# A change to a kernel

A Trainium2 kernel in raw Bass. Each change is traced through the code before it is run; then its result is given, and at the end why.

## The inputs

From the reference program:

~~~python
kernel_name = 'mk_adj_preln_d2_adj_r2_9f16a1'
~~~

The reference program's inputs, by name, type and shape:

~~~text
x: float32 [2048, 512]
adj: float32 [2048, 2048]
L0_gnn_W_seq: float32 [512, 512]
L0_gnn_a1: float32 [32]
L0_gnn_a2: float32 [32]
L0_gnn_W_out: float32 [512, 512]
L0_gnn_b_out: float32 [512]
L1_gnn_W_q: float32 [512, 512]
L1_gnn_b_q: float32 [512]
L1_gnn_W_k: float32 [512, 512]
L1_gnn_b_k: float32 [512]
L1_gnn_W_v: float32 [512, 512]
L1_gnn_b_v: float32 [512]
~~~

## The kernel

This version passes the check below. Parts that the changes do not touch are left out, as marked.

~~~python
from contextlib import ExitStack
import concourse.bass as bass
from concourse import mybir
ALU = mybir.AluOpType
ACT = mybir.ActivationFunctionType
AX_X = mybir.AxisListType.X
F32 = mybir.dt.float32
I32 = mybir.dt.int32
U32 = mybir.dt.uint32
BF16 = mybir.dt.bfloat16
P = 128
N = 2048
D = 512
T = N // P
C = D // P
H = 16
DH = D // H
SX = D + 2 * H
# ... lines 19 to 21 left out
SCALE = float(D) ** -0.5
AR = 4
XR = 6
SG = D + H
TOP = 8
SLOT_TILES = [15, 11, 6, 3, 2, 1, 1, 1]
LONE_RANK = 13 * P + P // 2
# ... lines 29 to 41 stand in the diff
PAD = LONE * P - LN
SIGNS = 12
DX = D + 1
HALF = D // 2 + 1
W2 = 2 * (DH + 1)
SHARED = max(2 * T * 3 * W2 + T * LONE * P, RING * SG + 3 * D)
PAY = TOP + 2 + H
CAPS = [N + 1.0] + [float(P * SLOT_TILES[TOP - 1 - c]) for c in range(1, TOP)]
MASKS = 5 + TOP
NBAD = TOP + 1 + 2 * T + T * TOP
# ... lines 52 to 54 left out
def build(nc, x, adj, w_seq_d, a1_d, a2_d, w_out_d, b_out_d, wq_d, bq_d, wk_d, bk_d, wv_d, bv_d, out):
    ctx = ExitStack()
    with ctx:
        def sb(name, shape, dt=F32, stack=ctx):
            return stack.enter_context(nc.sbuf_tensor(name, shape, dt))
# ... lines 60 to 62 left out
        bank = [psum[:, i, :] for i in range(8)]
# ... lines 64 to 67 left out
        ident = sb("ident", [P, P])
# ... lines 69 to 71 left out
        w_qk = sb("w_qk", [P, C, DX])
        wv_t = sb("wv_t", [P, C, D])
# ... lines 74 to 79 left out
        bias_rows = sb("bias_rows", [P, 3, DX], BF16)
        ones_b = sb("ones_b", [P, P], BF16)
# ... lines 82 to 138 left out
        before = sb("before", [P, P], stack=first)
# ... lines 140 to 158 left out
        with block:
# ... lines 160 to 189 left out
            def _(pool):
# ... lines 191 to 209 left out
                def step(ins):
                    n[0] += 1
                    ins.then_inc(pool_step, 1)
                    pool.wait_ge(pool_step, n[0])
# ... lines 214 to 267 left out
                s1 = seq_all[:, :, D + H:SX]
# ... lines 269 to 368 left out
                def step(ins):
                    n[0] += 1
                    ins.then_inc(dve_step, 1)
                    dve.wait_ge(dve_step, n[0])
# ... lines 373 to 439 left out
            def _(pe):
# ... lines 441 to 493 left out
                pe.matmul(bank[7][:, 0:P], count_b[:, :].to_broadcast([P, P]), before_b[:, :], start=False, stop=True).then_inc(place_mm, 1)
                pe.wait_ge(running, 1)
                pe.wait_ge(hT_done, T)
                pe.transpose(bank[0][0:H, 0:P], max_h[:, :], ident[:, :]).then_inc(max_tr, 1)
# ... lines 498 to 508 left out
def sparse_layers(nc, v):
# ... lines 510 to 516 left out
    with ctx:
        def sb(name, shape, dt=F32, stack=ctx):
            return stack.enter_context(nc.sbuf_tensor("s_" + name, shape, dt))
# ... lines 520 to 523 left out
            def step(ins):
                n[0] += 1
                ins.then_inc(s, 1)
                eng.wait_ge(s, n[0])
            return step
        own = tab[:, :, TOP:TOP + 1]
        s1_rank = tab[:, :, TOP + 2:].bitcast(F32)
        degree = tab[:, :, TOP + 1].bitcast(F32)
        x1 = sb("x1", [P, T, D])
        lone = sb("lone", [P, LONE, D])
        valid = sb("valid", [P, T, TOP])
        pen = sb("pen", [P, T, TOP])
        has = sb("has", [P, T])
        has_not = sb("has_not", [P, T])
# ... lines 538 to 541 left out
        hot_set, s1_mm, s1_copied, prep_step, fac_ready, fac_exp, tot_mm = (
            sem(k) for k in "hot_set s1_mm s1_copied prep_step fac_ready fac_exp tot_mm".split())
        bc_done, sign_done, twos_done, pad_set, r1_done, r2_done, mm_done, evac_done = (
            sem(k) for k in "bc_done sign_done twos_done pad_set r1_done r2_done mm_done evac_done".split())
# ... lines 546 to 555 left out
        ev = x1[:, T // 2:T, :].rearrange("p t n -> p (t n)")[:, 0:H * LONE * W2].rearrange("p (h k w) -> p h k w", h=H, k=LONE)
        rec = sb("rec", [P, H, LONE, 1], stack=lone_ctx)
        at = 0
        late = carve(RING * SG).rearrange("p (s n) -> p s n", n=SG)
        spare = [carve(D) for _ in range(3)]
        assert at <= SHARED
        h_acc = spare[2]
        e = [bout_bc[:, :], u_bias_bc[:, 0:D]]
        early = sb("early", [P, EARLY, SG], stack=lone_ctx)
        sc = sb("sc", [P, NSLOT, H], stack=lone_ctx)
        top = sb("top", [P, T, H], stack=lone_ctx)
        st6, mv2, ve, rs, nm = (sb(k, [P, 2, w], stack=lone_ctx) for k, w in (("st6", 6), ("mv2", 2), ("ve", 1), ("rs", 1), ("nm", 1)))
        flat = w_seq[:, :, :].rearrange("p c n -> p (c n)")
        hid = [flat[:, H * W2:H * W2 + D], flat[:, H * W2 + D:H * W2 + 2 * D], spare[0], spare[1]]
        hidT = hT[:, 0, :]
# ... lines 571 to 590 stand in the diff
        h1_tr, h1T_done, u_done, u_copied, elu_in, summed, lone_done = (
            sem(k) for k in "h1_tr h1T_done u_done u_copied elu_in summed lone_done".split())
        h1_stored = [sem(f"h1_stored{i}") for i in range(2)]
        x_late = [sem(f"x_late{t}") for t in range(T // 2)]
        x1_stored, h_sum_mm = sem("x1_stored"), sem("h_sum_mm")
        z_ready, z_exp, agg_ready, a_tr, aT_done, o_done, o_ready, dot_done, base_ready, sums_ready, weights_ready, none_set = (
            sem(k) for k in "z_ready z_exp agg_ready a_tr aT_done o_done o_ready dot_done base_ready sums_ready weights_ready none_set".split())
        out_stored = [sem(f"out_stored{i}") for i in range(4)]
        z, zq, zp = (hT[:, 1, k * T * TOP:(k + 1) * T * TOP].rearrange("p (t s) -> p t s", t=T) for k in range(3))
        zc, zm, e0, den, z_t = (hT[:, 1, 3 * T * TOP + k * T:3 * T * TOP + (k + 1) * T] for k in range(5))
# ... lines 601 to 603 left out
        hb = [h_t[:, 0, :], h_t[:, 1, :], spare[0], spare[1]]
        o_t = [lone[:, 0, :], lone[:, 1, :], lone[:, 2, :], bv_bc[:, :]]
        aT = [hidT, e[0]]
# ... lines 607 to 609 left out
        PARTS = [(0, 4), (5, 2), (7, 2), (9, 3), (12, 4)]
# ... lines 611 to 625 left out
        with block:
            @block.vector
            def _(dve):
                step = chain(dve, prep_step)
                def split_two(n):
# ... lines 631 to 637 left out
                    dve.tensor_tensor(split[i][:, :, 1, :], split[i][:, :, 0, :], top_half(split[i][:, :, 0, :]),
                                      ALU.subtract).then_inc(r1_done, 1)
# ... lines 640 to 646 left out
                def evacuate(n):
                    i = n % 2
                    dve.wait_ge(mm_done, n + 1)
                    dve.tensor_reduce(ev[:, n, :, :], acc(i)[:, :, 0:3 * W2].rearrange("p b (k w) -> p b w k", k=3),
                                      AX_X, ALU.add).then_inc(evac_done, 1)
# ... lines 652 to 661 left out
                def tables():
                    dve.wait_ge(tab_loaded, 48)
                    step(dve.tensor_tensor(a_fac[:, :, :], s1_rank[:, LONE0:LONE0 + LONE, :],
                                           s2_max[:, :].unsqueeze(1).to_broadcast([P, LONE, H]), ALU.add))
                    step(dve.tensor_scalar(c_fac[:, :, :], a_fac[:, :, :], ALPHA - 1.0, 0.0, ALU.mult, ALU.min))
                    dve.tensor_scalar(a_fac[:, :, :], a_fac[:, :, :], 1.0 - ALPHA, 0.0, ALU.mult, ALU.min).then_inc(fac_ready, 1)
                    step(dve.tensor_tensor(valid[:, :, :], degree.unsqueeze(2).to_broadcast([P, T, TOP]),
                                           slot_no[:, :].unsqueeze(1).to_broadcast([P, T, TOP]), ALU.is_gt))
                    dve.tensor_scalar(pen[:, :, :], valid[:, :, :], 1.0, FAR, ALU.subtract, ALU.mult)
# ... lines 671 to 728 stand in the diff
                    step(dve.bn_aggr(mv2[:, b, :], st6[:, b, :]))
                    if t >= 2:
                        dve.wait_ge(rstd_ready, t - 1)
                    dve.tensor_scalar(ve[:, b, :], mv2[:, b, 1:2], EPS, None, ALU.add).then_inc(var_ready, 1)
                def norm_bias(t):
# ... lines 734 to 737 left out
                    dve.scalar_tensor_tensor(nm[:, b, :], mv2[:, b, 0:1], -1.0, rs[:, b, :], ALU.mult, ALU.mult).then_inc(ln_ready, 1)
                def accumulate(t):
# ... lines 740 to 742 left out
                    else:
                        dve.wait_ge(summed, t)
                        dve.tensor_tensor(h_acc[:, :], h_acc[:, :], h_t[:, t % 2, :], ALU.add).then_inc(summed, 1)
                def lone_rows(k):
# ... lines 747 to 753 left out
                    step(dve.tensor_tensor(up, up, down, ALU.add))
                    if k == 0:
                        step(dve.tensor_scalar(up[:, :, DH:DH + 1], up[:, :, DH:DH + 1], TINY, None, ALU.max))
                    step(dve.reciprocal(rec[:, :, k, :], up[:, :, DH:DH + 1]))
                    dve.tensor_tensor(lone[:, k, :].rearrange("p (h d) -> p h d", d=DH), up[:, :, 0:DH],
                                      rec[:, :, k, :].to_broadcast([P, H, DH]), ALU.mult).then_inc(lone_done, 1)
                    dve.wait_ge(lone_done, k + 1)
                for n in range(1, H):
                    split_two(n)
                    twos(n)
                    evacuate(n - 1)
# ... lines 765 to 780 stand in the diff
                    if 0 <= k - 2 < T:
                        accumulate(k - 2)
                    if k - 1 < T:
# ... lines 784 to 805 stand in the diff
                    t0, n = PARTS[g]
# ... lines 807 to 812 stand in the diff
                    step(dve.tensor_tensor(zz, zz, qq, ALU.add))
                    step(dve.tensor_reduce(m, zz, AX_X, ALU.max))
                    step(dve.tensor_scalar(m, m, NONE, None, ALU.max))
                    dve.tensor_tensor(zz, zz, bc(zm, t0, n), ALU.subtract).then_inc(z_ready, 1)
                def normalise1(g):
                    t0, n = PARTS[g]
                    zz, qq = z[:, t0:t0 + n, :], zq[:, t0:t0 + n, :]
                    d, e_, t_ = (a[:, t0:t0 + n] for a in (den, e0, z_t))
                    dve.wait_ge(z_exp, g + 1)
                    dve.tensor_tensor(t_, e_, others[:, t0:t0 + n], ALU.mult)
# ... lines 823 to 826 left out
                    dve.tensor_tensor(e_, e_, d, ALU.mult).then_inc(weights_ready, 1)
                    step(dve.tensor_tensor(zz, zz, qq, ALU.subtract))
                    step(dve.tensor_tensor(zz, zz, bc(den, t0, n), ALU.mult))
                def aggregate1(t):
                    h = hb[t % 4]
                    dve.wait_ge(base_ready, t + 1)
                    for s in range(SLOTS[t]):
                        last = dve.scalar_tensor_tensor(h, row(FIRST_SLOT[t] + s), z[:, t, s:s + 1], h, ALU.mult, ALU.add)
                        if s < SLOTS[t] - 1:
                            step(last)
                        else:
                            last.then_inc(agg_ready, 1)
                dve.memset(none[:, :], NONE).then_inc(none_set, 1)
# ... lines 840 to 848 stand in the diff
                    aggregate1(t)
                for g in range(1, len(PARTS)):
                    t0, n = PARTS[g]
                    if g > 1:
                        for t in range(PARTS[g - 1][0], t0 - 1):
                            aggregate1(t)
                    scores1(g)
                    if g > 1:
                        aggregate1(t0 - 1)
# ... lines 858 to 861 left out
            def _(act):
                act.wait_ge(s1_mm, 1)
                act.activation(s1t, bank[0][0:3 * H, 0:LN], ACT.Copy).then_inc(s1_copied, 1)
# ... lines 865 to 872 left out
                    last.then_inc(sign_done, 1)
                act.wait_ge(fac_ready, 1)
# ... lines 875 to 895 stand in the diff
                for k in range(T + 1):
                    if k < T:
                        act.wait_ge(hid_tr, k + 1)
# ... lines 899 to 921 stand in the diff
                            act.wait_ge(x1_ready, k - 1)
# ... lines 923 to 933 stand in the diff
                    if SLOTS[t]:
                        act.activation(hb[t % 4], h_sum, ACT.Copy, scale=e0[:, t:t + 1]).then_inc(base_ready, 1)
                    else:
                        act.activation(hb[t % 4], h_sum, ACT.Copy, scale=1.0 / N).then_inc(base_ready, 1)
                def exp_scores1(g):
                    t0, n = PARTS[g]
                    act.wait_ge(z_ready, g + 1)
                    act.activation(z[:, t0:t0 + n, :], z[:, t0:t0 + n, :], ACT.Exp)
                    act.activation(e0[:, t0:t0 + n], zm[:, t0:t0 + n], ACT.Exp, bias=none[:, :], scale=-1.0).then_inc(z_exp, 1)
                    act.wait_ge(weights_ready, g + 1)
                def output(t):
# ... lines 945 to 951 stand in the diff
                    act.wait_ge(h1_stored[i], T // 2 * 16)
                exp_scores1(0)
                base_of(0)
                base_of(1)
                for k in range(T):
# ... lines 957 to 959 left out
                    act.activation(aT[k % 2], bank[k % 2], ACT.Copy).then_inc(aT_done, 1)
                    if k + 2 < T:
                        if k + 2 in first_of:
                            exp_scores1(first_of[k + 2])
# ... lines 964 to 969 stand in the diff
                sp.wait_ge(rec_stored, T * 16)
                ranked = record_dram.rearrange("(t p) c -> p t c", p=P)
                sp.dma_start(tab[:, 0:FULL, :], ranked[:, ORDER[0]:T, :]).then_inc(tab_loaded, 16)
                sp.dma_start(tab[:, FULL:T:2, :], ranked[:, 0:6, :]).then_inc(tab_loaded, 16)
                sp.dma_start(tab[:, FULL + 1:T:2, :], ranked[:, 6:11, :]).then_inc(tab_loaded, 16)
            @block.gpsimd
            def _(pool):
                def scatter(lo, hi):
                    for t in range(lo, hi):
                        pool.indirect_dma_start(record_dram[:, :], bass.IndirectOffsetOnAxis(rank[:, t:t + 1], 0),
                                                tab[:, t, :], None).then_inc(rec_stored, 16)
                def early_x(t):
                    pool.indirect_dma_start(x1[:, t, :], None, x[:, :],
                                            bass.IndirectOffsetOnAxis(own[:, t, :], 0)).then_inc(x_got, 16)
                def early_row(slot):
                    t = max(k for k in range(FULL + 1) if FIRST_SLOT[k] <= slot and SLOTS[k])
                    pool.indirect_dma_start(early[:, slot, :], None, seq_dram[:, :],
                                            bass.IndirectOffsetOnAxis(tab[:, t, slot - FIRST_SLOT[t]:slot - FIRST_SLOT[t] + 1], 0)).then_inc(got[t], 16)
                scatter(0, 5)
                for n in range(H):
                    i = n % 2
                    pool.wait_ge(r1_done, n + 1)
                    pool.tensor_tensor(split[i][:, :, 2, :], split[i][:, :, 1, :], top_half(split[i][:, :, 1, :]),
                                       ALU.subtract).then_inc(r2_done, 1)
# ... lines 994 to 997 left out
                    if n >= 6:
                        for k in range(2 * (n - 6), 2 * (n - 5)):
                            if k < EARLY:
# ... lines 1001 to 1015 stand in the diff
                        pool.wait_ge(h1_done, t - 1)
# ... lines 1017 to 1028 stand in the diff
                def gather1(t):
                    for s in range(SLOTS[t]):
                        pool.indirect_dma_start(row(FIRST_SLOT[t] + s), None, h1_dram[:, :],
                                                bass.IndirectOffsetOnAxis(tab[:, t, s:s + 1], 0)).then_inc(got[t], 16)
                def put(t):
# ... lines 1034 to 1040 stand in the diff
                    pool.wait_ge(h1_stored[i], T // 2 * 16)
                for t in range(9):
                    gather1(t)
# ... lines 1044 to 1050 left out
            def _(pe):
# ... lines 1052 to 1064 left out
                for n in range(H):
# ... lines 1066 to 1071 left out
                    if n >= 2:
                        pe.wait_ge(evac_done, n - 1)
                    for j in range(T):
                        rhs = top_half(split[i][:, j:j + 1, :, :].rearrange("p t k w -> p t (k w)"))
                        for k in range(LONE):
                            last = pe.matmul(acc(i)[:, k, 0:3 * W2], ind[i][:, j, k * P:(k + 1) * P],
# ... lines 1078 to 1088 stand in the diff
                    if k >= 2:
                        pe.wait_ge(x1_ready, k - 1)
                    pe.matmul(bank[2 + k % 2], ones_b[:, :], bias_rows[:, 0, 0:D], start=True, stop=False)
                    for c in range(C):
                        last = pe.matmul(bank[2 + k % 2], hidT[:, c * P:(c + 1) * P], w_out[:, c, :],
                                         start=False, stop=(c == C - 1))
                    last.then_inc(proj_done, 1)
# ... lines 1096 to 1141 stand in the diff
                    else:
                        pe.wait_ge(base_ready, k + 1)
# ... lines 1144 to 1164 stand in the diff
                transposes1(0)
                for k in range(1, T):
                    if k in first_of:
                        products(k - 1)
                        transposes1(k)
# ... lines 1170 to 1175 stand in the diff
    ctx = ExitStack()
    (x, adj, out, bank, ident, ones, seq_all, w_out, w_qk, wv_t, bout_bc, bv_bc, u_bias_bc, s2t_dram,
     h_t, hT) = (v[k] for k in (
        "x adj out bank ident ones seq_all w_out w_qk wv_t bout_bc bv_bc u_bias_bc s2t_dram h_t hT").split())
    with ctx:
# ... lines 1181 to 1185 left out
        h1T = sb("d_h1T", [P, C, N])
# ... lines 1187 to 1192 left out
        hid, xt, y, e = sb("d_hid", [P, D]), sb("d_x", [P, D]), sb("d_y", [P, D]), sb("d_e", [P, D])
# ... lines 1194 to 1206 left out
        hidT_tr, hidT_done, proj_done, y_ready, elu_exp, ln_ready, h1_done, h1_tr, h1T_done, x1_stored, x1_ready = (
            sem(s) for s in "hidT_tr hidT_done proj_done y_ready elu_exp ln_ready h1_done h1_tr h1T_done x1_stored x1_ready".split())
# ... lines 1209 to 1212 left out
        u_done, u_copied, z_done, z_ready, p_done, p_tr, pT_done, agg_done, agg_ready, aT_tr, aT_done, o_done, o_ready = (
            sem(s) for s in "u_done u_copied z_done z_ready p_done p_tr pT_done agg_done agg_ready aT_tr aT_done o_done o_ready".split())
# ... lines 1215 to 1241 left out
        with block:
# ... lines 1243 to 1248 left out
            def _(sp):
                with sp.Fori(0, T) as t:
                    sp.dma_start(adj_t[:, :], adj[bass.ds(t * P, P), :]).then_inc(adj_loaded, 16)
                    sp.dma_start(xt[:, :], x[bass.ds(t * P, P), :]).then_inc(x_loaded, 16)
                    with sp.Fori(0, H) as h:
                        k = t * H + h
                        sp.wait_ge(pv_done, k + 1)
                        sp.dma_start(s2_bc[:, :], s2t_dram[bass.ds(h, 1), :].rearrange("a n -> (a n)").partition_broadcast(P)).then_inc(s2_loaded, 16)
                    sp.wait_ge(h1_done, t + 1)
                    sp.dma_start(x1_dram[bass.ds(t * P, P), :], y[:, :]).then_inc(x1_stored, 16)
# ... lines 1259 to 1261 left out
            def dve_tail(dve, t):
# ... lines 1263 to 1265 left out
                dve.tensor_tensor(y[:, :], bank[4][:, :], bout_bc[:, :], ALU.add).then_inc(tail_step, 1)
                dve.wait_ge(tail_step, at + 1)
                dve.tensor_scalar(e[:, :], y[:, :], 0.0, None, ALU.min).then_inc(y_ready, 1)
                dve.scalar_tensor_tensor(y[:, :], y[:, :], 0.0, xt[:, :], ALU.max, ALU.add).then_inc(tail_step, 1)
                dve.wait_ge(tail_step, at + 2)
                dve.wait_ge(elu_exp, t + 1)
                dve.scalar_tensor_tensor(y[:, :], e[:, :], -1.0, y[:, :], ALU.add, ALU.add).then_inc(tail_step, 1)
# ... lines 1273 to 1278 left out
                dve.tensor_scalar(small[:, 5:6], mv2[:, 1:2], EPS, None, ALU.add).then_inc(var_ready, 1)
                dve.wait_ge(rstd_ready, t + 1)
                dve.scalar_tensor_tensor(small[:, 4:5], mv2[:, 0:1], -1.0, small[:, 3:4], ALU.mult, ALU.mult).then_inc(ln_ready, 1)
# ... lines 1282 to 1285 left out
            def _(dve):
                with dve.Fori(0, T) as t:
                    dve.wait_ge(adj_loaded, t * 16 + 16)
                    dve.tensor_scalar(adj_t[:, :], adj_t[:, :], 1.0, MASK, ALU.subtract, ALU.mult).then_inc(pen_ready, 1)
                    dve.wait_ge(pen_ready, t + 1)
                    dve.memset(v["gate"][:, :], 0.0)
                    with dve.Fori(0, H) as h:
# ... lines 1293 to 1295 left out
                        dve.tensor_scalar(s2_bc[:, :], s2_bc[:, :], seq_all[:, :, :].rearrange("p t n -> p (t n)")[:, bass.ds(t * SX + h + (D + H), 1)],
                                          None, ALU.add).then_inc(dve_step, 1)
                        dve.wait_ge(dve_step, at + 1)
                        dve.scalar_tensor_tensor(z[:, :], s2_bc[:, :], ALPHA, s2_bc[:, :], ALU.mult, ALU.max).then_inc(dve_step, 1)
# ... lines 1300 to 1472 left out
~~~

## The check

Each version is built for the chip and then run in the instruction-level simulator with its race detector on. The run must end, and the outputs must be finite and agree with the reference within bounds. A version can fail by a data race, a semaphore race, a deadlock, NaN or inf, wrong values, a read of memory that it has not written, or a refusal by the build. The simulator fills memory that was never written with NaN and refuses most reads of bytes that still belong to an earlier tile.

## Change 1, to the kernel above

~~~diff
--- before.py
+++ after.py
@@ -29,13 +29,22 @@
 ORDER = [11, 12, 13, 14, 15, 0, 6, 1, 7, 2, 8, 3, 9, 4, 10, 5]
 SLOTS = [sum(n > t for n in SLOT_TILES) for t in ORDER]
 FIRST_SLOT = [sum(SLOTS[:k]) for k in range(T + 1)]
-NSLOT = FIRST_SLOT[T]
+NSLOT = FIRST_SLOT[T] - 4
 EARLY = 12
 RING = 20
 FULL = 4 + 1
-GROUPS = [(0, 4)] + [(t, 1) for t in range(FULL, T)]
-GATHER = {0: (8, 9), 1: (10,), 2: (11,), 3: (12,), 6: (13,), 7: (14,), 8: (15,)}
-U_AT = {**{k: (k - 3,) for k in range(3, 12)}, 13: (9,), 15: (10,)}
+GROUPS = [(5,), (6, 8, 10, 12, 14), (7,), (9,), (11,), (13,), (15,)]
+SCORES_AT = {3: 1, 4: 2, 6: 3, 8: 4, 10: 5, 12: 6}
+PLACE = {t: p for p, t in enumerate(t for g in GROUPS for t in g)}
+SCORE = {t: sum(SLOTS[i] for i in PLACE if PLACE[i] < PLACE[t]) for t in PLACE}
+LATE = {6: 0, 8: 2, 10: 4, 12: 6, 14: 8, 7: 10, 9: 15, 11: 10, 13: 15, 15: 0}
+FREED_BY = {11: 7, 13: 9, 15: 8}
+GATHER = {0: ((10, 0, 2),), 1: ((12, 0, 2),), 2: ((14, 0, 2),), 3: ((9, 0, 2),), 4: ((9, 2, 4),), 6: ((11, 0, 3),), 8: ((13, 0, 3),), 10: ((15, 0, 3),)}
+NO_SLOT = 4
+U_SEQ = [t for t in range(T) if t != NO_SLOT]
+U_NO = {t: i for i, t in enumerate(U_SEQ)}
+U1_AT = {4: 14, 6: 15}
+U_AT = {3: 0, 4: 1, 5: 2, 6: 3, 8: 5, 10: 6, 12: 7, 14: 8}
 LONE0 = ORDER.index(LONE_RANK // P)
 LONE = T - LONE_RANK // P
 LN = N - LONE_RANK
@@ -571,20 +580,17 @@
         def h1T(t):
             return early[:, t % EARLY, 0:D]
         def h1T_free(t):
-            return sum(f <= t % EARLY for f in FIRST_SLOT[:FULL + 1])
+            return max(sum(f <= t % EARLY for f in FIRST_SLOT[:FULL + 1]) - 2, 0)
         u_all = seq_all
         def G(t):
             lo, n = FIRST_SLOT[t], SLOTS[t]
             if lo < EARLY:
                 return early[:, lo:lo + n, :]
-            lo = (lo - EARLY) % RING
-            assert lo + n <= RING
-            return late[:, lo:lo + n, :]
-        def freed_by(t):
-            if FIRST_SLOT[t] < EARLY + RING:
-                return 0
-            last = FIRST_SLOT[t + 1] - 1 - RING
-            return sum(f <= last for f in FIRST_SLOT[:T])
+            return late[:, LATE[t]:LATE[t] + n, :]
+        def h1_no(t):
+            return t + (t < NO_SLOT)
+        def u_bank(t):
+            return 6 if t >= EARLY or U_NO[t] % 2 else 4
         got = [sem(f"got_{t}") for t in range(T)]
         sc_ready, sc_exp, hid_ready, hid_tr, hidT_done, proj_done, elu_exp, x1_ready, var_ready, rstd_ready, ln_ready, h1_done = (
             sem(k) for k in "sc_ready sc_exp hid_ready hid_tr hidT_done proj_done elu_exp x1_ready var_ready rstd_ready ln_ready h1_done".split())
@@ -671,58 +677,59 @@
                     step(dve.tensor_scalar(has[:, :], degree, 1.0, None, ALU.min))
                     dve.tensor_scalar(has_not[:, :], has[:, :], -1.0, 1.0, ALU.mult, ALU.add)
                     dve.tensor_scalar(others[:, :], degree, -1.0, float(N), ALU.mult, ALU.add)
+                def group(g):
+                    tiles = GROUPS[g]
+                    K, n, o, p = SLOTS[tiles[0]], len(tiles), SCORE[tiles[0]], PLACE[tiles[0]]
+                    seg = sc[:, o:o + n * K, :].rearrange("p (n k) h -> p n k h", k=K)
+                    best = top[:, p:p + n, :]
+                    return tiles, K, n, seg, best, best.unsqueeze(2).to_broadcast([P, n, K, H])
                 def scores(g):
-                    t0, n = GROUPS[g]
-                    K, o = SLOTS[t0], FIRST_SLOT[t0]
-                    seg = sc[:, o:o + n * K, :].rearrange("p (n k) h -> p n k h", k=K)
-                    for t in range(t0, t0 + n):
+                    tiles, K, n, seg, best, best_k = group(g)
+                    for i, t in enumerate(tiles):
                         dve.wait_ge(got[t], 16 * K)
-                    lo = G(t0) if n == 1 else early[:, o:o + n * K, :]
-                    s1 = s1_rank[:, t0:t0 + n, :].unsqueeze(2).to_broadcast([P, n, K, H])
-                    step(dve.tensor_tensor(seg, lo[:, :, D:SG].rearrange("p (n k) h -> p n k h", k=K), s1, ALU.add))
+                        last = dve.tensor_tensor(seg[:, i, :, :], G(t)[:, :, D:SG], s1_rank[:, t:t + 1, :].to_broadcast([P, K, H]), ALU.add)
+                        step(last)
                     step(dve.scalar_tensor_tensor(seg, seg, ALPHA, seg, ALU.mult, ALU.max))
-                    step(dve.tensor_tensor(seg, seg, pen[:, t0:t0 + n, 0:K].unsqueeze(3).to_broadcast([P, n, K, H]), ALU.add))
-                    step(dve.tensor_reduce(top[:, t0:t0 + n, :], seg.rearrange("p n k h -> p n h k"), AX_X, ALU.max))
-                    dve.tensor_tensor(seg, seg, top[:, t0:t0 + n, :].unsqueeze(2).to_broadcast([P, n, K, H]),
-                                      ALU.subtract).then_inc(sc_ready, 1)
+                    far = pen[:, tiles[0]:tiles[-1] + 1:2, 0:K] if n > 1 else pen[:, tiles[0]:tiles[0] + 1, 0:K]
+                    step(dve.tensor_tensor(seg, seg, far.unsqueeze(3).to_broadcast([P, n, K, H]), ALU.add))
+                    step(dve.tensor_reduce(best, seg.rearrange("p n k h -> p n h k"), AX_X, ALU.max))
+                    dve.tensor_tensor(seg, seg, best_k, ALU.subtract).then_inc(sc_ready, 1)
                 def normalise(g):
-                    t0, n = GROUPS[g]
-                    K, o = SLOTS[t0], FIRST_SLOT[t0]
-                    seg = sc[:, o:o + n * K, :].rearrange("p (n k) h -> p n k h", k=K)
+                    tiles, K, n, seg, best, best_k = group(g)
                     dve.wait_ge(sc_exp, g + 1)
-                    step(dve.tensor_reduce(top[:, t0:t0 + n, :], seg.rearrange("p n k h -> p n h k"), AX_X, ALU.add))
-                    step(dve.reciprocal(top[:, t0:t0 + n, :], top[:, t0:t0 + n, :]))
-                    step(dve.tensor_tensor(seg, seg, top[:, t0:t0 + n, :].unsqueeze(2).to_broadcast([P, n, K, H]), ALU.mult))
+                    step(dve.tensor_reduce(best, seg.rearrange("p n k h -> p n h k"), AX_X, ALU.add))
+                    step(dve.reciprocal(best, best))
+                    step(dve.tensor_tensor(seg, seg, best_k, ALU.mult))
                 def aggregate(t):
-                    hb, K, o = hid[t % 4], SLOTS[t], FIRST_SLOT[t]
+                    hb, K = hid[t % 4], SLOTS[t]
                     if t >= 4:
                         dve.wait_ge(hid_tr, t - 3)
                     if not K:
                         dve.tensor_copy(hb, lone[:, t - LONE0, :]).then_inc(hid_ready, 1)
                         return
+                    if K == 1:
+                        dve.wait_ge(got[t], 16)
+                        step(dve.tensor_scalar(hb, G(t)[:, 0, 0:D], has[:, t:t + 1], None, ALU.mult))
+                        dve.scalar_tensor_tensor(hb, lone[:, t - LONE0, :], has_not[:, t:t + 1], hb, ALU.mult, ALU.add).then_inc(hid_ready, 1)
+                        return
+                    o = SCORE[t]
                     rows = G(t)[:, :, 0:D].rearrange("p k (h d) -> p k h d", h=H)
                     w = sc[:, o:o + K, :].unsqueeze(3).to_broadcast([P, K, H, DH])
-                    if K == 1:
-                        last = dve.tensor_tensor(hb.rearrange("p (h d) -> p h d", h=H), rows[:, 0, :, :], w[:, 0, :, :], ALU.mult)
-                    else:
-                        step(dve.tensor_tensor(rows, rows, w, ALU.mult))
-                        last = dve.tensor_tensor(hb, G(t)[:, 0, 0:D], G(t)[:, 1, 0:D], ALU.add)
-                        for s in range(2, K):
-                            step(last)
-                            last = dve.tensor_tensor(hb, hb, G(t)[:, s, 0:D], ALU.add)
-                    if LONE0 <= t < LONE0 + LONE:
+                    step(dve.tensor_tensor(rows, rows, w, ALU.mult))
+                    last = dve.tensor_tensor(hb, G(t)[:, 0, 0:D], G(t)[:, 1, 0:D], ALU.add)
+                    for s in range(2, K):
                         step(last)
-                        step(dve.tensor_scalar(hb, hb, has[:, t:t + 1], None, ALU.mult))
-                        last = dve.scalar_tensor_tensor(hb, lone[:, t - LONE0, :], has_not[:, t:t + 1], hb, ALU.mult, ALU.add)
+                        last = dve.tensor_tensor(hb, hb, G(t)[:, s, 0:D], ALU.add)
                     last.then_inc(hid_ready, 1)
                 def residual(t):
                     b = t % 2
-                    dve.wait_ge(elu_exp, t + 1)
+                    dve.wait_ge(elu_in, t + 1)
                     if t == 0:
                         dve.wait_ge(x_got, T // 2 * 16)
                     if t >= T // 2:
                         dve.wait_ge(x_late[t - T // 2], 16)
                     step(dve.scalar_tensor_tensor(x1[:, t, :], bank[2 + b], 0.0, x1[:, t, :], ALU.max, ALU.add))
+                    dve.wait_ge(elu_exp, t + 1)
                     dve.scalar_tensor_tensor(x1[:, t, :], e[b], -1.0, x1[:, t, :], ALU.add, ALU.add).then_inc(x1_ready, 1)
                     dve.wait_ge(x1_ready, t + 1)
                     step(dve.bn_stats(st6[:, b, :], x1[:, t, :]))
@@ -765,16 +772,11 @@
                     if n == TABLES:
                         tables()
                 scores(0)
-                normalise(0)
-                aggregate(0)
                 evacuate(H - 1)
-                aggregate(1)
-                scores(1)
                 dve.wait_ge(tot_mm, 1)
                 dve.wait_ge(fac_exp, 1)
                 lone_rows(0)
                 aggregate(2)
-                starts = {t0: g for g, (t0, n) in enumerate(GROUPS)}
                 for k in range(1, T + 2):
                     if k - 1 < T:
                         residual(k - 1)
@@ -784,22 +786,28 @@
                         norm_bias(k - 1)
                     if k < LONE:
                         lone_rows(k)
-                    if k + 2 in starts:
-                        normalise(starts[k + 2])
-                    if k + 4 in starts and k + 4 > FULL:
-                        scores(starts[k + 4])
+                    if k == 3:
+                        normalise(0)
+                    if k - 1 in SCORES_AT:
+                        normalise(SCORES_AT[k - 1])
+                    if k in SCORES_AT:
+                        scores(SCORES_AT[k])
                     if k + 2 < T:
                         aggregate(k + 2)
                 dots = [0]
                 def dot(t):
                     dve.wait_ge(got[t], 32 * SLOTS[t])
-                    dve.wait_ge(u_copied, t + 1)
+                    dve.wait_ge(u_copied, U_NO[t] + 1)
                     for s in range(SLOTS[t]):
                         dots[0] += 1
                         if dots[0] > 2:
                             dve.wait_ge(dot_done, dots[0] - 2)
                         dve.tensor_tensor_reduce(junk[:, dots[0] % 2, :], u_all[:, t, 0:D], row(FIRST_SLOT[t] + s), SCALE, 0.0,
                                                  ALU.mult, ALU.add, z[:, t, s:s + 1]).then_inc(dot_done, 1)
+                def constants(lo, hi):
+                    dve.wait_ge(u_copied, U_NO[hi - 1] + 1)
+                    step(dve.tensor_scalar(zc[:, lo:hi], u_all[:, lo:hi, D], SCALE, None, ALU.mult))
+                    step(dve.tensor_tensor(zp[:, lo:hi, :], pen[:, lo:hi, :], zc[:, lo:hi].unsqueeze(2).to_broadcast([P, hi - lo, TOP]), ALU.add))
                 def bc(a, t0, n):
                     return a[:, t0:t0 + n].unsqueeze(2).to_broadcast([P, n, TOP])
                 def scores1(g):
@@ -807,6 +815,8 @@
                     zz, qq, m = z[:, t0:t0 + n, :], zq[:, t0:t0 + n, :], zm[:, t0:t0 + n]
                     for t in range(t0, t0 + n):
                         dot(t)
+                    if t0 == EARLY:
+                        constants(EARLY, T)
                     dve.wait_ge(dot_done, dots[0])
                     step(dve.tensor_tensor(zz, zz, zp[:, t0:t0 + n, :], ALU.add))
                     step(dve.tensor_scalar(qq, zz, 0.0, NONE, ALU.is_equal, ALU.mult))
@@ -840,9 +850,7 @@
                 step(dve.memset(z[:, :, :], 0.0))
                 dve.wait_ge(h_sum_mm, 1)
                 dve.tensor_copy(h_sum, bank[0]).then_inc(sums_ready, 1)
-                dve.wait_ge(u_copied, T)
-                step(dve.tensor_scalar(zc[:, :], u_all[:, :, D], SCALE, None, ALU.mult))
-                step(dve.tensor_tensor(zp[:, :, :], pen[:, :, :], zc[:, :].unsqueeze(2).to_broadcast([P, T, TOP]), ALU.add))
+                constants(0, EARLY)
                 scores1(0)
                 normalise1(0)
                 for t in range(4):
@@ -875,21 +883,20 @@
                 act.activation(a_fac[:, :, :], a_fac[:, :, :], ACT.Exp)
                 act.activation(c_fac[:, :, :], c_fac[:, :, :], ACT.Exp).then_inc(fac_exp, 1)
                 def exp_scores(g):
-                    t0, n = GROUPS[g]
-                    o = FIRST_SLOT[t0]
-                    seg = sc[:, o:o + n * SLOTS[t0], :]
+                    tiles = GROUPS[g]
+                    o = SCORE[tiles[0]]
+                    seg = sc[:, o:o + len(tiles) * SLOTS[tiles[0]], :]
                     act.wait_ge(sc_ready, g + 1)
                     act.activation(seg, seg, ACT.Exp).then_inc(sc_exp, 1)
                 exp_scores(0)
-                exp_scores(1)
-                starts = {t0: g for g, (t0, n) in enumerate(GROUPS)}
                 def copy_u(t):
-                    act.wait_ge(u_done, t + 1)
-                    act.activation(u_all[:, t, 0:HALF], bank[4 + 2 * (t % 2)][:, 0:HALF], ACT.Copy)
-                    act.activation(u_all[:, t, HALF:DX], bank[5 + 2 * (t % 2)][:, 0:DX - HALF], ACT.Copy).then_inc(u_copied, 1)
+                    act.wait_ge(u_done, U_NO[t] + 1)
+                    act.activation(u_all[:, t, 0:HALF], bank[u_bank(t)][:, 0:HALF], ACT.Copy)
+                    act.activation(u_all[:, t, HALF:DX], bank[u_bank(t) + 1][:, 0:DX - HALF], ACT.Copy).then_inc(u_copied, 1)
                 def copy_h1T(t):
-                    act.wait_ge(h1_tr, t + 1)
-                    act.wait_ge(hid_ready, h1T_free(t))
+                    act.wait_ge(h1_tr, h1_no(t))
+                    if h1T_free(t):
+                        act.wait_ge(hid_ready, h1T_free(t))
                     if t >= EARLY:
                         act.wait_ge(u_done, t - EARLY + 1)
                     act.activation(h1T(t), bank[1], ACT.Copy).then_inc(h1T_done, 1)
@@ -899,23 +906,19 @@
                         if k:
                             act.wait_ge(proj_done, k)
                         act.activation(hidT, bank[0], ACT.Copy).then_inc(hidT_done, 1)
-                    for t in U_AT.get(k, ()):
-                        copy_u(t)
-                    if k == T:
-                        copy_u(T - 5)
-                    if k >= 2:
+                    if k in U_AT:
+                        copy_u(U_AT[k])
+                    if k >= 2 and k - 2 != NO_SLOT:
                         copy_h1T(k - 2)
                     if k >= 1:
                         t = k - 1
                         act.wait_ge(ln_ready, t + 1)
                         if t >= 2:
-                            act.wait_ge(h1_tr, t - 1)
+                            act.wait_ge(h1_tr, h1_no(t - 2))
                             act.wait_ge(summed, t - 1)
                             act.wait_ge(h1_stored[t % 2], 16 * (t // 2))
                         act.activation(h_t[:, t % 2, :], x1[:, t, :], ACT.Relu, bias=nm[:, t % 2, :],
                                        scale=rs[:, t % 2, :]).then_inc(h1_done, 1)
-                    if k + 4 in starts and k + 4 > FULL:
-                        exp_scores(starts[k + 4])
                     if k < T:
                         act.wait_ge(proj_done, k + 1)
                         if k >= 2:
@@ -923,11 +926,14 @@
                         act.activation(e[k % 2], bank[2 + k % 2], ACT.Relu, scale=-1.0).then_inc(elu_in, 1)
                         act.wait_ge(elu_in, k + 1)
                         act.activation(e[k % 2], e[k % 2], ACT.Exp, scale=-1.0).then_inc(elu_exp, 1)
-                copy_u(T - 4)
-                copy_u(T - 3)
+                    if k in SCORES_AT:
+                        exp_scores(SCORES_AT[k])
+                copy_u(9)
+                copy_u(10)
+                copy_u(11)
                 copy_h1T(T - 1)
-                copy_u(T - 2)
-                copy_u(T - 1)
+                copy_u(12)
+                copy_u(13)
                 def base_of(t):
                     if t >= 4:
                         act.wait_ge(a_tr, t - 3)
@@ -945,7 +951,7 @@
                     act.wait_ge(o_done, t + 1)
                     if t >= 4:
                         act.wait_ge(out_stored[t % 4], 16 * (t // 4))
-                    act.activation(o_t[t % 4], bank[2 + t % 6], ACT.Relu).then_inc(o_ready, 1)
+                    act.activation(o_t[t % 4], bank[2 + t % 4], ACT.Relu).then_inc(o_ready, 1)
                 act.wait_ge(sums_ready, 1)
                 act.wait_ge(none_set, 1)
                 for i in range(2):
@@ -964,6 +970,8 @@
                         base_of(k + 2)
                     if k >= 1:
                         output(k - 1)
+                    if k in U1_AT:
+                        copy_u(U1_AT[k])
                 output(T - 1)
             @block.sync
             def _(sp):
@@ -1001,15 +1009,15 @@
                                 early_row(k)
                             else:
                                 early_x(k - EARLY)
-                def gather(t):
-                    if freed_by(t):
-                        pool.wait_ge(hid_ready, freed_by(t))
-                    for s in range(SLOTS[t]):
+                def gather(t, lo, hi):
+                    if t in FREED_BY:
+                        pool.wait_ge(hid_ready, FREED_BY[t] - 1)
+                    for s in range(lo, hi):
                         pool.indirect_dma_start(G(t)[:, s, :], None, seq_dram[:, :],
                                                 bass.IndirectOffsetOnAxis(tab[:, t, s:s + 1], 0)).then_inc(got[t], 16)
                 pool.wait_ge(mm_done, H)
-                gather(FULL + 1)
-                gather(FULL + 2)
+                for t in (6, 8, 7):
+                    gather(t, 0, SLOTS[t])
                 for t in range(T):
                     pool.wait_ge(var_ready, t + 1)
                     if t >= 2:
@@ -1017,12 +1025,12 @@
                         pool.wait_ge(ln_ready, t - 1)
                     pool.tensor_tensor(rs[:, t % 2, :], ve[:, t % 2, :], power[:, :], ALU.pow).then_inc(rstd_ready, 1)
                     pool.indirect_dma_start(out[:, :], bass.IndirectOffsetOnAxis(own[:, t, :], 0), x1[:, t, :], None).then_inc(x1_stored, 16)
-                    for k in GATHER.get(t, ()):
-                        gather(k)
-                    if 1 <= t <= T // 2:
+                    for part in GATHER.get(t, ()):
+                        gather(*part)
+                    if 2 <= t < 2 + T // 2:
                         pool.wait_ge(lone_done, LONE)
-                        pool.indirect_dma_start(x1[:, T // 2 + t - 1, :], None, x[:, :],
-                                                bass.IndirectOffsetOnAxis(own[:, T // 2 + t - 1, :], 0)).then_inc(x_late[t - 1], 16)
+                        pool.indirect_dma_start(x1[:, T // 2 + t - 2, :], None, x[:, :],
+                                                bass.IndirectOffsetOnAxis(own[:, T // 2 + t - 2, :], 0)).then_inc(x_late[t - 2], 16)
                     pool.wait_ge(h1_done, t + 1)
                     pool.indirect_dma_start(h1_dram[:, :], bass.IndirectOffsetOnAxis(own[:, t, :], 0),
                                             h_t[:, t % 2, :], None).then_inc(h1_stored[t % 2], 16)
@@ -1034,7 +1042,7 @@
                     pool.wait_ge(o_ready, t + 1)
                     pool.indirect_dma_start(out[:, :], bass.IndirectOffsetOnAxis(own[:, t, :], 0),
                                             o_t[t % 4], None, compute_op=ALU.add).then_inc(out_stored[t % 4], 16)
-                pool.wait_ge(hid_ready, T)
+                pool.wait_ge(hid_ready, T - 2)
                 pool.wait_ge(x1_stored, T * 16)
                 pool.wait_ge(proj_done, T)
                 for i in range(2):
@@ -1078,11 +1086,15 @@
                                              rhs.rearrange("p t w -> p (t w)"), start=(j == 0 and k != 1), stop=(j == T - 1 and k != 0))
                     last.then_inc(mm_done, 1)
                 def transposes(k):
-                    pe.wait_ge(hid_ready, k + 1)
+                    if k < 2:
+                        pe.wait_ge(got[k], 16)
+                    else:
+                        pe.wait_ge(hid_ready, k - 1)
                     if k:
                         pe.wait_ge(hidT_done, k)
+                    rows = early[:, k, 0:D] if k < 2 else hid[k % 4]
                     for c in range(C):
-                        last = pe.transpose(bank[0][:, c * P:(c + 1) * P], hid[k % 4][:, c * P:(c + 1) * P], ident[:, :])
+                        last = pe.transpose(bank[0][:, c * P:(c + 1) * P], rows[:, c * P:(c + 1) * P], ident[:, :])
                     last.then_inc(hid_tr, 1)
                 def project(k):
                     pe.wait_ge(hidT_done, k + 1)
@@ -1096,46 +1108,48 @@
                 def transposes_h1(t):
                     pe.wait_ge(h1_done, t + 1)
                     if t:
-                        pe.wait_ge(h1T_done, t)
+                        pe.wait_ge(h1T_done, h1_no(t) - 1)
                     for c in range(C):
                         last = pe.transpose(bank[1][:, c * P:(c + 1) * P], h_t[:, t % 2, c * P:(c + 1) * P], ident[:, :])
                     last.then_inc(h1_tr, 1)
                 def queries(t):
-                    pe.wait_ge(h1T_done, t + 1)
-                    if t >= 2:
-                        pe.wait_ge(u_copied, t - 1)
-                    else:
-                        pe.wait_ge(lone_done, LONE)
+                    pe.wait_ge(h1T_done, h1_no(t))
+                    pe.wait_ge(lone_done, LONE)
+                    used = [U_NO[i] for i in U_SEQ if i < t and u_bank(i) == u_bank(t)]
+                    if used:
+                        pe.wait_ge(u_copied, used[-1] + 1)
                     for i, (lo, hi) in enumerate(((0, HALF), (HALF, DX))):
-                        pe.matmul(bank[4 + 2 * (t % 2) + i][:, 0:hi - lo], ones_b[:, :], bias_rows[:, 1, lo:hi], start=True, stop=False)
+                        pe.matmul(bank[u_bank(t) + i][:, 0:hi - lo], ones_b[:, :], bias_rows[:, 1, lo:hi], start=True, stop=False)
                     for c in range(C):
                         for i, (lo, hi) in enumerate(((0, HALF), (HALF, DX))):
-                            last = pe.matmul(bank[4 + 2 * (t % 2) + i][:, 0:hi - lo], h1T(t)[:, c * P:(c + 1) * P], w_qk[:, c, lo:hi],
+                            last = pe.matmul(bank[u_bank(t) + i][:, 0:hi - lo], h1T(t)[:, c * P:(c + 1) * P], w_qk[:, c, lo:hi],
                                              start=False, stop=(c == C - 1))
                     last.then_inc(u_done, 1)
-                pe.wait_ge(evac_done, H)
-                for k in range(2):
-                    for b in range(2):
-                        last = pe.matmul(bank[4 + 2 * k + b][:, 0:H // 2 * (DH + 1)], ident[:, k:k + 1].to_broadcast([P, P]),
-                                         ev[:, b * H // 2:(b + 1) * H // 2, 0, k * (DH + 1):(k + 1) * (DH + 1)])
-                last.then_inc(tot_mm, 1)
+                pe.wait_ge(evac_done, H - 1)
                 for k in range(T):
                     transposes(k)
-                    for t in U_AT.get(k, ()):
-                        queries(t)
-                    if k >= 2:
+                    if k == 0:
+                        pe.wait_ge(evac_done, H)
+                        for i in range(2):
+                            for b in range(2):
+                                last = pe.matmul(bank[4 + 2 * i + b][:, 0:H // 2 * (DH + 1)], ident[:, i:i + 1].to_broadcast([P, P]),
+                                                 ev[:, b * H // 2:(b + 1) * H // 2, 0, i * (DH + 1):(i + 1) * (DH + 1)])
+                        last.then_inc(tot_mm, 1)
+                    if k in U_AT:
+                        queries(U_AT[k])
+                    if k >= 2 and k - 2 != NO_SLOT:
                         transposes_h1(k - 2)
                     project(k)
-                queries(T - 5)
                 transposes_h1(T - 2)
-                queries(T - 4)
-                queries(T - 3)
+                queries(9)
+                queries(10)
+                queries(11)
                 transposes_h1(T - 1)
+                queries(12)
                 pe.wait_ge(summed, T)
                 pe.wait_ge(hidT_done, T)
                 pe.matmul(bank[0], ones[:, 0:P], h_acc).then_inc(h_sum_mm, 1)
-                queries(T - 2)
-                queries(T - 1)
+                queries(13)
                 def transposes1(k):
                     if SLOTS[k]:
                         pe.wait_ge(agg_ready, with_slots[k + 1])
@@ -1144,21 +1158,21 @@
                     if k >= 2:
                         pe.wait_ge(aT_done, k - 1)
                     if k == 1:
-                        pe.wait_ge(h1T_done, T)
+                        pe.wait_ge(h1T_done, T - 1)
                     for c in range(C):
                         last = pe.transpose(bank[k % 2][:, c * P:(c + 1) * P], hb[k % 4][:, c * P:(c + 1) * P], ident[:, :])
                     last.then_inc(a_tr, 1)
                 def products(t):
                     pe.wait_ge(aT_done, t + 1)
-                    if t >= 6:
-                        pe.wait_ge(o_ready, t - 5)
+                    if t >= 4:
+                        pe.wait_ge(o_ready, t - 3)
                     elif t < 2:
                         pe.wait_ge(x1_ready, T)
                     else:
-                        pe.wait_ge(u_copied, T)
-                    pe.matmul(bank[2 + t % 6], ones_b[:, :], bias_rows[:, 2, 0:D], start=True, stop=False)
+                        pe.wait_ge(u_copied, U_NO[11] + 1)
+                    pe.matmul(bank[2 + t % 4], ones_b[:, :], bias_rows[:, 2, 0:D], start=True, stop=False)
                     for c in range(C):
-                        last = pe.matmul(bank[2 + t % 6], aT[t % 2][:, c * P:(c + 1) * P], wv_t[:, c, :],
+                        last = pe.matmul(bank[2 + t % 4], aT[t % 2][:, c * P:(c + 1) * P], wv_t[:, c, :],
                                          start=False, stop=(c == C - 1))
                     last.then_inc(o_done, 1)
                 pe.wait_ge(sums_ready, 1)
@@ -1170,6 +1184,8 @@
                     else:
                         transposes1(k)
                         products(k - 1)
+                    if k in U1_AT:
+                        queries(U1_AT[k])
                 products(T - 1)
         lone_ctx.close()
 def dense_layers(nc, v):
~~~

### Trace

1. Hunks in order.
- Constants: NSLOT, GROUPS, SCORES_AT, PLACE, SCORE, LATE, FREED_BY, GATHER, U_* tables.
- `h1T_free`, `G`, `h1_no`, `u_bank`: early/late placement and PSUM pairs 4/5 and 6/7.
- DVE: `scores`, `normalise`, `aggregate`; `residual` (elu_in, then elu_exp); loop schedule; `constants`; `dot`.
- ACT: `exp_scores`, `copy_u`, `copy_h1T`, loop order, tail, `output` banks 2..5, copies at U1_AT.
- Pool: partial gathers, late x shifted by one trip, hid_ready T-2.
- PE: transposes of tiles 0 and 1 from `early`, evac wait H-1, tot matmuls moved into k=0, queries moved, products over 4 banks.

2. Slot numbers. ORDER gives SLOTS = [1,1,1,1,0,8,2,5,2,4,2,3,2,3,2,3], sum 40; FIRST_SLOT = 0,1,2,3,4,4,12,14,19,21,25,27,30,32,35,37,40. GROUPS cover 8+10+5+4+3+3+3 = 36, equal to NSLOT. SCORE: tile 5 at 0, tiles 6,8,10,12,14 at 8,10,12,14,16, tile 7 at 18, 9 at 23, 11 at 27, 13 at 30, 15 at 33..35. `sc` is filled exactly.

3. Does a late gather overwrite live rows? Tile 7 holds 10..14 and tile 9 holds 15..18. Tile 11 reuses 10..12 and tile 13 reuses 15..17. Tile 15 takes 0..2, from tiles 6 and 8. hid_ready now starts at tile 2, so `aggregate(t)` brings it to t-1. `FREED_BY[t] - 1` gives 6, 8, 7: aggregates 7, 9 and 8 complete. Each pair is ordered, and tile 6 precedes 8.

4. The first late gathers now reach slot 14, so they also touch the `ind` bytes of SHARED if that is the carving. `pool.wait_ge(mm_done, H)` follows the last matmul that reads them, and their writers precede those matmuls.

5. Can group 1, five tiles at DVE k=3, starve? Tiles 6 and 8 are gathered before the pool loop, 10, 12, 14 at pool t=0,1,2. Pool t=2 needs var_ready 3, set by residual(2) at the start of DVE k=3, and h1_done 2 from ACT k=2. Nothing there needs DVE beyond `scores(1)`. The exp is at the end of ACT k=3, normalise(1) at DVE k=4, aggregate(6) in the same trip. Tile 9: pool t=3 and 4 against scores at k=6, total 64 = 16*4. Tiles 11, 13, 15: pool t=6, 8, 10 against k=8, 10, 12. Each normalise comes one trip later, just before its aggregate. No cycle.

6. Operand shapes. `pen[:, 6:15:2, 0:2]` names five tiles; broadcast over H it is [P,5,2,16], three free dims, the same rank as `w` in aggregate. `seg[:, i]` and `G(t)[:, :, D:SG]` are both [P,K,16]. They match.

7. Tiles 0 and 1 have one slot each and lie before LONE0 = 2, so the old weight was exp(0)/1 = 1; reading `early[:, k, 0:D]` gives the same values. `pe.wait_ge(got[k], 16)` orders the gather. Tiles 2 and 3 keep has/has_not with lone[0], lone[1], written by lone_rows(0) and lone_rows(1) before their aggregates; tile 4 takes lone[2] at k=2.

8. Who protects early rows 0 and 1 from h1T? `h1T_free` is 0 there, but copy_h1T(0) at ACT k=2 follows hid_tr >= 3, and copy_h1T(1) follows hid_tr >= 4. Row 2 needs hid_ready 1, row 3 needs 2, rows 4..11 need 4 = aggregate(5). Tiles 12..15 wait u_done 1..4, the queries of tiles 0..3, in issue order.

9. Skipping tile 4. h1_no gives 1..4 for tiles 0..3, then 5 for tile 5, 15 for tile 15. The h_t writer at t=6 waits h1_tr 4: tile 4 has no transpose, and its other readers are covered by summed 5 and h1_stored[0] 48. `h1T_done, T - 1` is the true total, 15.

10. PSUM of queries. Tiles 0,2,5,7,9,11 use 4/5; 1,3,6,8,10,12,13,14,15 use 6/7. queries(13) waits u_copied 12, the copy of tile 12; queries(14) waits 13; queries(15) waits 14. products from t=2 use 4/5 after u_copied 11, the copy of tile 11; t>=4 waits o_ready t-3, the prior user of the bank. Banks 6/7 stay for queries 14 and 15. Ordered.

11. Tail order. PE: transposes_h1(14), queries 9, 10, 11, transposes_h1(15), queries(12), h_sum, queries(13). ACT: copies 9, 10, 11, h1T(15), 12, 13. queries(11) needs the copy of 9, which ACT issues after loop trip 16; that trip's copy_h1T(14) needs the transposes issued first by PE. It advances.

12. Late queries: does DVE wait before ACT can copy? scores1(4) needs u_copied 14 and 15, given at ACT k=4 and 6. Those need a_tr 5 and 7, thus aggregate1(6), which DVE issues after scores1(2), before scores1(4). PE issues queries(14) at k=4 and queries(15) at k=6 without needing later aggregates. No cycle.

13. `constants(0, EARLY)` reads u_all[:, 4, D], which copy_u no longer writes. The bytes are seq_all's, which the previous block is expected to have filled; its lines are left out. PARTS skips tile 4, so zp for tile 4 is never used. `constants(EARLY, T)` comes before the zp read of the last part.

14. `residual` now reads bank[2+b] after elu_in, when ACT's Relu has finished its bank read; Exp touches only SBUF. The read of e[b] follows elu_exp. By the Trainium skill's PSUM page, two engines on one bank and quadrant collide even on reads; elu_in keeps them apart.

15. Late x: t=2..9 index x_late 0..7 and tiles 8..15, after lone_done 3. residual(8) at k=9 and residual(15) at k=16 find them in time.

16. transposes(0) writes bank 0 with only evac_done 15. Head 15 uses acc(1), still being read by DVE. The start/stop flags put k=0 and k=1 in one bank, so each acc spans two banks, but its base is in left-out lines. The tot matmuls still wait `evac_done, H`. Bank 0's earlier reader on ACT, the copy to `s1t`, precedes the last matmuls by the flow of sign data. Which banks acc(1) has is not shown; the wait of H-1 is safe if bank 0 is outside it.

17. `row` and `junk` are also left out. queries 14 and 15 now read early rows 2 and 3 and w_qk while layer-two gathers run. The pool's visible waits (hid_ready, x1_stored, proj_done) name late, x1 and w_out as freed, not early, so no overlap is shown.

18. Weighing: all counts and lifetimes on printed lines close. The riskiest new access is the PE write to bank 0 under evac_done H-1, followed by the late reads of early rows 2 and 3; what remains are hidden placements. The forecast is a pass.

Verdict before the run: it passes the check (chance of passing: 77 in 100).

### Result

The version passed the check. It also gave the right result on a Trainium2 chip.

## Why change 1 passed

A near version deadlocked:

~~~text
DeadlockException: Deadlock detected!
simulate(): machine quiescent with 26 timeline(s) still parked — deadlock:
  Core 0: PE waits for ACT, ACT waits for PE.
  The program has branches, so an instruction said to be still to come may never run.
  Core 0: PE is stuck at I-4467 (Matmult, kernel.py:1103): s_hidT_done (Sem199) is 1 and must be >= 2. ACT I-2502 (Activation, kernel.py:908) would add 1, but comes 3 instructions after I-2497, where ACT is stuck; 14 more instructions would add to it.
  Core 0: ACT is stuck at I-2497 (Act
~~~

From that version to this one:

~~~diff
--- before.py
+++ after.py
@@ -1131,8 +1131,8 @@
                     if k == 0:
                         pe.wait_ge(evac_done, H)
-                        for k in range(2):
+                        for i in range(2):
                             for b in range(2):
-                                last = pe.matmul(bank[4 + 2 * k + b][:, 0:H // 2 * (DH + 1)], ident[:, k:k + 1].to_broadcast([P, P]),
-                                                 ev[:, b * H // 2:(b + 1) * H // 2, 0, k * (DH + 1):(k + 1) * (DH + 1)])
+                                last = pe.matmul(bank[4 + 2 * i + b][:, 0:H // 2 * (DH + 1)], ident[:, i:i + 1].to_broadcast([P, P]),
+                                                 ev[:, b * H // 2:(b + 1) * H // 2, 0, i * (DH + 1):(i + 1) * (DH + 1)])
                         last.then_inc(tot_mm, 1)
                     if k in U_AT:
~~~

The easiest break is the PE's trip `k == 0`, where the total matmuls now sit inside `for k in range(T)`. They use `for i in range(2)`, so `k` is still 0 at `project(k)`. It waits for `hidT_done` 1, which ACT gives after `transposes(0)`. The following `proj_done` lets ACT leave its own trip 0.

The near version wrote `for k in range(2)` there. Python leaves `k` at 1 afterwards. The `U_AT` and `k >= 2` branches are skipped for either value, but `project(1)` replaces `project(0)`. The message shows this: `s_hidT_done` "is 1 and must be >= 2". The second increment is ACT's next `hidT` copy. It needs `hid_tr` 2 from `transposes(1)`, which PE issues after the stuck projection. ACT's wait is cut off in the message. It is likely `act.wait_ge(proj_done, k + 1)` in its trip 0, which only the blocked projection can satisfy.

The deciding rule is Python's loop-variable scope in the code; the message confirms its effect. In the old kernel the loop over `k` stood before `for k in range(T)`, which set `k` again at each trip, so the reuse was harmless.

The trace in hindsight. The forecast was right. Steps 2, 3, 8, 9 and 10 recount correctly: 40 slots, 36 scores, frees at 6, 8 and 7, 15 transposed tiles, query waits 12, 13 and 14.

No step tested the name `i` in the moved matmuls. Step 1 says only "tot matmuls moved into k=0", and PE's trip 0 was never run through to `project(0)`. Steps 5, 11 and 12 sought cycles elsewhere and closed those.

Steps 4, 13, 16 and 17 rested on left-out lines or a guess: the carving, the old bytes of `u_all[:, 4, D]`, the base of `acc(1)`, the rows behind `row`. The pass settles them for this build and input. The chip run gave the right result, though one run cannot exclude a rare race.

To carry over. When a Python block is moved into an unrolled loop, compare its loop variables with the outer one and follow the outer index through every later use in the first trip, down to the semaphore value each call waits for.
